# A change to a kernel

A Trainium2 kernel in Tile for eight cores. Each change is traced through the code before it is run; then its result is given, and at the end why.

## The kernel

This version passes the check below.

~~~python
import numpy as np
import concourse.bass as bass
import concourse.tile as tile
from concourse import mybir
from concourse.kernels.custom_comms.mesh import tile_mesh_allgather_device
BF = mybir.dt.bfloat16
F32 = mybir.dt.float32
ALU = mybir.AluOpType
ACTF = mybir.ActivationFunctionType
X = mybir.AxisListType.X
L = 37
NB = 8
T = NB * L
TP = 100
NT = 3
NTOK = TP * NT
A_POS = (1, 3, 5, 7)
def input_shard_spec():
    return {"x": (("core_a", "core_b", "hbm"), None, None, None)}
def kernel(tc: tile.TileContext, ins: dict, outs: list) -> None:
    nc = tc.nc
    out = outs[0]
    x = ins["x"]
    consts = np.zeros((128, 128 + 2), np.float32)
    consts[:, :128] = np.eye(128)
    cpos = np.arange(128)
    consts[:, 128] = ((cpos // 16) % 2 == 0)
    consts[:, 129] = ((cpos // 16) % 2 == 1)
    ind = np.zeros((2, NTOK), np.float32)
    for t in range(T):
        ind[1 if t % L == 0 else 0, t] = 1.0
    consts_d = nc.inline_tensor(consts, name="consts_tab")
    ind_d = nc.inline_tensor(ind, name="ind_tab")
    from contextlib import ExitStack
    with ExitStack() as es:
        wp = es.enter_context(tc.sbuf_pool(name="wp", bufs=1))
        sp = es.enter_context(tc.sbuf_pool(name="sp", bufs=1))
        hp = es.enter_context(tc.sbuf_pool(name="hp", bufs=1))
        dp = es.enter_context(tc.tile_pool(name="dp", bufs=1, space=bass.MemoryType.DRAM))
        pp = es.enter_context(tc.psum_pool(name="pp", bufs=1))
        def bank(shape, dtype, name):
            return pp.tile(shape, dtype, name=name, tag="w", bufs=6)
        xs = sp.tile([96, 3, 768], BF, name="xs")
        xv = x.rearrange("b c (k r) w -> b k c (r w)", r=8)
        for b in range(NB):
            eng = nc.sync if b % 2 == 0 else nc.scalar
            eng.dma_start(out=xs[b * 12:(b + 1) * 12], in_=xv[b])
        tokw = sp.tile([128, 768], BF, name="tokw")
        nc.scalar.dma_start(out=tokw[:], in_=ins["L0_tok_w"][:, :])
        ctab = sp.tile([128, 130], F32, name="ctab")
        nc.sync.dma_start(out=ctab[:], in_=consts_d[:, :])
        idb = sp.tile([128, 128], BF, name="idb")
        nc.vector.tensor_copy(idb[:], ctab[:, 0:128])
        idf = ctab[:, 0:128]
        indt = sp.tile([2, NTOK], BF, name="indt")
        nc.gpsimd.dma_start(out=indt[:], in_=ind_d[:, :])
        bc2 = sp.tile([2, 128], BF, name="bc2")
        nc.gpsimd.dma_start(out=bc2[0:1], in_=ins["L0_tok_b"][None, :])
        nc.gpsimd.dma_start(out=bc2[1:2], in_=ins["cls_tok"][0])
        wq = sp.tile([128, 128], BF, name="wq")
        wk = sp.tile([128, 128], BF, name="wk")
        wv = sp.tile([128, 128], BF, name="wv")
        wd = sp.tile([128, 128], BF, name="wd")
        nc.gpsimd.dma_start(out=wq[:], in_=ins["L0_attn_Wq"][:, :])
        nc.gpsimd.dma_start(out=wk[:], in_=ins["L0_attn_Wk"][:, :])
        mw = sp.tile([16, 128], BF, name="mw")
        nc.gpsimd.dma_start(out=mw[0:8], in_=ins["L0_attn_mixing"][:, :])
        nc.gpsimd.dma_start(out=mw[8:16], in_=ins["L0_attn_Wb"][:, :])
        nc.gpsimd.dma_start(out=wv[:], in_=ins["L0_attn_Wv"][:, :])
        nc.gpsimd.dma_start(out=wd[:], in_=ins["L0_attn_Wd"][:, :])
        bd = sp.tile([1, 128], BF, name="bd")
        nc.gpsimd.dma_start(out=bd[:], in_=ins["L0_attn_bd"][None, :])
        gt = sp.tile([128, 72], F32, name="gt")
        nc.gpsimd.dma_start(out=gt[:, 0:8], in_=ins["L0_ffn_g1"][:, :])
        nc.gpsimd.dma_start(out=gt[:, 8:72].rearrange("d (g e) -> d g e", g=8), in_=ins["L0_ffn_g2"].rearrange("g d e -> d g e"))
        b1n = sp.tile([64, 256], BF, name="b1n")
        nc.gpsimd.dma_start(out=b1n[:], in_=ins["L0_ffn_b1"].rearrange("g e h -> (g e) h"))
        b2n = sp.tile([64, 128], BF, name="b2n")
        nc.gpsimd.dma_start(out=b2n[:], in_=ins["L0_ffn_b2"].rearrange("g e h -> (g e) h"))
        w1s, w2s = [], []
        for g in range(8):
            w1 = wp.tile([128, 8, 256], BF, name=f"w1_{g}")
            nc.sync.dma_start(out=w1[:], in_=ins["L0_ffn_W1"][g].rearrange("e d h -> d e h"))
            w2 = wp.tile([128, 8, 2, 128], BF, name=f"w2_{g}")
            nc.sync.dma_start(out=w2[:], in_=ins["L0_ffn_W2"][g].rearrange("e (p j) d -> p e j d", j=2))
            w1s.append(w1)
            w2s.append(w2)
        ones = sp.tile([1, 128], BF, name="ones")
        nc.vector.memset(ones[:], 1.0)
        epst = sp.tile([128, 1], F32, name="epst")
        nc.vector.memset(epst[:], 1e-5)
        pw = bank([128, 6, 128], BF, "pw")
        for k in range(6):
            nc.tensor.transpose(pw[:, k, :], tokw[:, k * 128:(k + 1) * 128], idb[:])
        wT = sp.tile([128, 6, 128], BF, name="wT")
        nc.vector.tensor_copy(wT[:], pw[:])
        pm = bank([128, 16], BF, "pm")
        nc.tensor.transpose(pm[:], mw[:], idb[0:16, 0:16])
        mwT = sp.tile([128, 16], F32, name="mwT")
        nc.vector.tensor_scalar(mwT[:], pm[:], 0.25, None, op0=ALU.mult)
        wkm = sp.tile([128, 8, 128], BF, name="wkm")
        for h in range(8):
            nc.vector.tensor_scalar(wkm[:, h, :], wk[:], mwT[:, h:h + 1], None, op0=ALU.mult)
        M = sp.tile([128, 8, 128], BF, name="M")
        for i in range(2):
            pM = bank([128, 4, 128], F32, f"pM{i}")
            nc.tensor.matmul(pM[:], lhsT=wq[:], rhs=wkm[:, i * 4:(i + 1) * 4, :], start=True, stop=True)
            nc.vector.tensor_copy(M[:, i * 4:(i + 1) * 4, :], pM[:])
        pv = bank([128, 2, 128], BF, "pv")
        nc.tensor.transpose(pv[:, 0, :], wv[:], idb[:])
        nc.tensor.transpose(pv[:, 1, :], wd[:], idb[:])
        wvd = sp.tile([128, 2, 128], BF, name="wvd")
        nc.scalar.copy(wvd[:], pv[:])
        pT = sp.tile([128, 6, NTOK], BF, name="pT")
        nc.gpsimd.memset(pT[:], 0.0)
        xr = sp.tile([96, 3, 6, 8, 16], BF, name="xr")
        for c in range(3):
            nc.vector.tensor_copy(xr[:, c], xs[:, c].rearrange("p (i w j) -> p w i j", i=8, w=6))
            pt = bank([128, 6, 96], BF, f"pt{c}")
            for w in range(6):
                nc.tensor.transpose(pt[:, w, :], xr[:, c, w].rearrange("p i j -> p (i j)"), idb[0:96, 0:96])
            ptv = pt.rearrange("p w (b k s) -> p s b k w", b=8, s=2)
            for s in range(2):
                for bh in range(2):
                    bs = slice(bh * 4, bh * 4 + 4)
                    dst = pT[:, c * 2 + s, bh * 4 * L:(bh * 4 + 4) * L].rearrange("p (b l) -> p b l", l=L)[:, :, 1:37].rearrange("p b (k w) -> p b k w", w=6)
                    if bh == 0:
                        nc.vector.tensor_copy(dst, ptv[:, s, bs])
                    else:
                        nc.scalar.copy(dst, ptv[:, s, bs])
        h_ps = pp.tile([TP, NT, 128], F32, name="h_ps", tag="h", bufs=1)
        first = True
        for j in range(NT):
            ts = slice(j * TP, (j + 1) * TP)
            for k in range(6):
                nc.tensor.matmul(h_ps[:, j, :], lhsT=pT[:, k, ts], rhs=wT[:, k, :], start=first, stop=False, skip_group_check=True)
                first = False
            nc.tensor.matmul(h_ps[:, j, :], lhsT=indt[:, ts], rhs=bc2[:], start=False, stop=True, skip_group_check=True)
        def layernorm(outs_, name):
            st = sp.tile([TP, NT, 6], F32, name=name + "st")
            mv = sp.tile([TP, NT, 2], F32, name=name + "mv")
            lv = sp.tile([TP, NT], F32, name=name + "lv")
            rs = sp.tile([TP, NT], F32, name=name + "rs")
            for j in range(NT):
                nc.vector.bn_stats(st[:, j, :], h_ps[:, j, :])
                nc.vector.bn_aggr(mv[:, j, :], st[:, j, :])
            nc.scalar.activation(lv[:], mv[:, :, 1], ACTF.Ln, bias=epst[0:TP, :])
            nc.scalar.activation(rs[:], lv[:], ACTF.Exp, scale=-0.5)
            for j in range(NT):
                nc.vector.tensor_scalar(outs_[:, j, :], h_ps[:, j, :], mv[:, j, 0:1], rs[:, j:j + 1], op0=ALU.subtract, op1=ALU.mult)
        xn = sp.tile([TP, NT, 128], BF, name="xn")
        layernorm(xn, "l1")
        pxt = bank([128, NT, TP], BF, "pxt")
        for j in range(NT):
            nc.tensor.transpose(pxt[:, j, :], xn[:, j, :], idb[0:TP, 0:TP])
        xnT = sp.tile([128, NTOK], BF, name="xnT")
        nc.vector.tensor_copy(xnT[:], pxt.rearrange("p j t -> p (j t)"))
        AT = sp.tile([128, NB * 8 * L + 4], BF, name="AT")
        nc.gpsimd.memset(AT[:, NB * 8 * L:], 0.0)
        ATv = AT[:, 0:NB * 8 * L].rearrange("p (b h l) -> p b h l", b=NB, h=8)
        for h in range(8):
            pA = bank([128, T], F32, f"pA{h}")
            nc.tensor.matmul(pA[:], lhsT=M[:, h, :], rhs=xnT[:, 0:T], start=True, stop=True)
            pAv = pA.rearrange("p (b l) -> p b l", b=NB)
            if h % 2 == 0:
                nc.vector.tensor_scalar(ATv[:, :, h, :], pAv, mwT[:, 8 + h:9 + h], None, op0=ALU.add)
            else:
                nc.scalar.activation(ATv[:, :, h, :], pAv, ACTF.Identity, bias=mwT[:, 8 + h:9 + h])
        vs = sp.tile([L, NB, 128], BF, name="vs")
        for gi in range(2):
            pvv = bank([L, 4, 128], F32, f"pvv{gi}")
            for b in range(4):
                bb = gi * 4 + b
                nc.tensor.matmul(pvv[:, b, :], lhsT=xnT[:, bb * L:(bb + 1) * L], rhs=wvd[:, 0, :], start=True, stop=True)
            nc.scalar.copy(vs[:, gi * 4:gi * 4 + 4, :], pvv[:])
        PT = sp.tile([L, NB, 3 * 100], BF, name="PT")
        ctxT = sp.tile([128, NTOK], BF, name="ctxT")
        nc.gpsimd.memset(ctxT[:, T:], 0.0)
        for gi in range(2):
            pS = bank([100, 12, L], F32, f"pS{gi}")
            for b in range(4):
                bb = gi * 4 + b
                for ch in range(3):
                    o = bb * 8 * L + ch * 100
                    nc.tensor.matmul(pS[:, b * 3 + ch, :], lhsT=AT[:, o:o + 100], rhs=xnT[:, bb * L:(bb + 1) * L], start=True, stop=True)
            mx = sp.tile([100, 12], F32, name=f"mx{gi}")
            nc.vector.tensor_reduce(mx[:], pS[:], axis=X, op=ALU.max)
            sb = sp.tile([100, 12, L], F32, name=f"sb{gi}")
            nc.vector.tensor_tensor(sb[:], pS[:], mx.unsqueeze(2).to_broadcast([100, 12, L]), op=ALU.subtract)
            ex = sp.tile([100, 12, L], F32, name=f"ex{gi}")
            nc.scalar.activation(ex[:], sb[:], ACTF.Exp)
            sm = sp.tile([100, 12], F32, name=f"sm{gi}")
            nc.vector.tensor_reduce(sm[:], ex[:], axis=X, op=ALU.add)
            rc = sp.tile([100, 12], F32, name=f"rc{gi}")
            nc.vector.reciprocal(rc[:], sm[:])
            P = sp.tile([100, 12, L], BF, name=f"P{gi}")
            nc.vector.tensor_tensor(P[:], ex[:], rc.unsqueeze(2).to_broadcast([100, 12, L]), op=ALU.mult)
            for hb in range(2):
                pPT = bank([L, 6, 100], BF, f"pPT{gi}{hb}")
                for i in range(6):
                    nc.tensor.transpose(pPT[:, i, :], P[:, hb * 6 + i, :], idb[0:100, 0:100])
                b0 = gi * 4 + hb * 2
                dst = PT[:, b0:b0 + 2, :].rearrange("p b (c k) -> p (b c) k", c=3)
                if hb == 0:
                    nc.vector.tensor_copy(dst, pPT[:])
                else:
                    nc.scalar.copy(dst, pPT[:])
            pC = bank([128, 4, 2, L], F32, f"pC{gi}")
            for b in range(4):
                bb = gi * 4 + b
                for hp_ in range(4):
                    nc.tensor.matmul(pC[32 * hp_:32 * hp_ + 32, b], lhsT=vs[:, bb, 32 * hp_:32 * hp_ + 32],
                                     rhs=PT[:, bb, hp_ * 74:(hp_ + 1) * 74], start=True, stop=True, tile_position=(0, 32 * hp_))
            tmp = sp.tile([128, 4, L], F32, name=f"ct{gi}")
            nc.scalar.activation(tmp[:], pC[:, :, 0, :], ACTF.Copy, scale=ctab[:, 128:129])
            nc.vector.scalar_tensor_tensor(ctxT[:, gi * 4 * L:(gi * 4 + 4) * L].rearrange("p (b l) -> p b l", b=4),
                                           pC[:, :, 1, :], ctab[:, 129:130], tmp[:], op0=ALU.mult, op1=ALU.add)
        for j in range(NT):
            ts = slice(j * TP, (j + 1) * TP)
            nc.tensor.matmul(h_ps[:, j, :], lhsT=ctxT[:, ts], rhs=wvd[:, 1, :], start=False, stop=False, skip_group_check=True)
            nc.tensor.matmul(h_ps[:, j, :], lhsT=ones[:, 0:TP], rhs=bd[:], start=False, stop=True, skip_group_check=True)
        xf = sp.tile([TP, NT, 128], F32, name="xf")
        layernorm(xf, "l2")
        pxf = bank([128, NT, TP], F32, "pxf")
        for j in range(NT):
            nc.tensor.transpose(pxf[:, j, :], xf[:, j, :], idf[0:TP, 0:TP])
        xfT = sp.tile([128, NTOK], F32, name="xfT")
        xtT = sp.tile([128, NTOK], BF, name="xtT")
        nc.vector.tensor_copy(xtT[:], pxf.rearrange("p j t -> p (j t)"))
        nc.scalar.copy(xfT[:], pxf.rearrange("p j t -> p (j t)"))
        pl = bank([TP, NT, 72], F32, "pl")
        for j in range(NT):
            nc.tensor.matmul(pl[:, j, :], lhsT=xfT[:, j * TP:(j + 1) * TP], rhs=gt[:], start=True, stop=True)
        R = NT * 9
        def rt(name, shape=(TP, R, 8)):
            return sp.tile(list(shape), F32, name=name)
        def bc8(ap):
            return ap.unsqueeze(2).to_broadcast([TP, R, 8])
        plv = pl.rearrange("p j (r e) -> p (j r) e", e=8)
        m1, lz, ez, nz, m2, sel, cu, den, rden = rt("m1", (TP, R)), rt("lz"), rt("ez"), rt("nz"), rt("m2", (TP, R)), rt("sel"), rt("cu"), rt("den", (TP, R)), rt("rden", (TP, R))
        nc.vector.tensor_reduce(m1[:], plv, axis=X, op=ALU.max)
        nc.vector.tensor_tensor(lz[:], plv, bc8(m1[:]), op=ALU.subtract)
        nc.scalar.activation(ez[:], lz[:], ACTF.Exp)
        nc.vector.tensor_scalar(nz[:], lz[:], 0.0, -1e30, op0=ALU.is_ge, op1=ALU.mult)
        nc.vector.tensor_tensor(nz[:], nz[:], lz[:], op=ALU.add)
        nc.vector.tensor_reduce(m2[:], nz[:], axis=X, op=ALU.max)
        nc.vector.tensor_tensor(sel[:], lz[:], bc8(m2[:]), op=ALU.is_ge)
        nc.vector.tensor_tensor(cu[:], sel[:], ez[:], op=ALU.mult)
        nc.vector.tensor_reduce(den[:], cu[:], axis=X, op=ALU.add)
        nc.vector.reciprocal(rden[:], den[:])
        c1 = rt("c1", (TP, NT, 8))
        cv = cu.rearrange("p (j r) e -> p j r e", j=NT)
        rv = rden.rearrange("p (j r) -> p j r", j=NT)
        nc.vector.tensor_tensor(c1[:], cv[:, :, 0, :], rv[:, :, 0:1].to_broadcast([TP, NT, 8]), op=ALU.mult)
        nc.vector.tensor_tensor(c1[:], c1[:], rv[:, :, 1:9], op=ALU.mult)
        cg = sp.tile([TP, NT, 8, 8], BF, name="cg")
        for j in range(NT):
            nc.vector.tensor_tensor(cg[:, j], cv[:, j, 1:9, :], c1[:, j].unsqueeze(2).to_broadcast([TP, 8, 8]), op=ALU.mult)
        pcT = bank([64, NT, TP], BF, "pcT")
        for j in range(NT):
            nc.tensor.transpose(pcT[:, j, :], cg[:, j].rearrange("p g e -> p (g e)"), idb[0:TP, 0:TP])
        cT = sp.tile([64, NTOK], BF, name="cT")
        nc.vector.tensor_copy(cT[:], pcT.rearrange("p j t -> p (j t)"))
        cd = dp.tile([64, T], BF, name="cd")
        nc.sync.dma_start(out=cd[:], in_=cT[:, 0:T])
        cbc = []
        for g in range(8):
            cb = wp.tile([128, 8, T], BF, name=f"cb{g}")
            nc.sync.dma_start(out=cb[:], in_=cd[g * 8:(g + 1) * 8, :].partition_broadcast(128))
            cbc.append(cb)
        pb = bank([128, 2, 64], BF, "pb")
        b1v = b1n.rearrange("e (p j) -> e j p", j=2)
        for j in range(2):
            nc.tensor.transpose(pb[:, j, :], b1v[:, j, :], idb[0:64, 0:64])
        b1T = sp.tile([128, 2, 64], F32, name="b1T")
        nc.vector.tensor_copy(b1T[:], pb[:])
        nb1 = sp.tile([128, 64], F32, name="nb1")
        nc.vector.tensor_scalar(nb1[:], pb[:, 1, :], -1.0, None, op0=ALU.mult)
        b1b = sp.tile([128, 64], BF, name="b1b")
        nc.vector.tensor_copy(b1b[:], pb[:, 1, :])
        BT = sp.tile([128, 8, 8], BF, name="BT")
        nc.gpsimd.memset(BT[:], 0.0)
        y_ps = pp.tile([128, T], F32, name="y_ps", tag="y", bufs=1)
        started = False
        for g in range(8):
            w1v = w1s[g].rearrange("d e (p j) -> d e j p", j=2)
            for e in range(8):
                hb = hp.tile([128, 2, T], BF, name="hb", tag="hb", bufs=10)
                hg = hp.tile([128, 2, T], BF, name="hg", tag="hg", bufs=4)
                useA = e in A_POS
                for j in range(2):
                    z = bank([128, T], F32, "z")
                    nc.tensor.matmul(z[:], lhsT=w1v[:, e, j, :], rhs=xtT[:, 0:T], start=True, stop=True)
                    if j == 1 and useA:
                        nc.vector.scalar_tensor_tensor(hg[:, 1, :], z[:], nb1[:, g * 8 + e:g * 8 + e + 1], cbc[g][:, e, :], op0=ALU.max, op1=ALU.mult)
                    else:
                        nc.scalar.activation(hb[:, j, :], z[:], ACTF.Relu, bias=b1T[:, j, g * 8 + e:g * 8 + e + 1])
                if useA:
                    nc.vector.tensor_tensor(hg[:, 0, :], hb[:, 0, :], cbc[g][:, e, :], op=ALU.mult)
                else:
                    nc.vector.tensor_tensor(hg[:], hb[:], cbc[g][:, e, :].unsqueeze(1).to_broadcast([128, 2, T]), op=ALU.mult)
                for j in range(2):
                    nc.tensor.matmul(y_ps[:], lhsT=w2s[g][:, e, j, :], rhs=hg[:, j, :], start=not started, stop=False, skip_group_check=True)
                    started = True
            pB = bank([128, 8], F32, "pB")
            for e in A_POS:
                nc.tensor.matmul(pB[:, e:e + 1], lhsT=w2s[g][:, e, 1, :], rhs=b1b[:, g * 8 + e:g * 8 + e + 1], start=True, stop=True)
            nc.scalar.copy(BT[:, g, 1::2], pB[:, 1::2])
        pBT = bank([64, 128], BF, "pBT")
        nc.tensor.transpose(pBT[:], BT.rearrange("p g e -> p (g e)"), idb[:])
        Bm = sp.tile([64, 128], BF, name="Bm")
        nc.vector.tensor_tensor(Bm[:], pBT[:], b2n[:], op=ALU.add)
        nc.tensor.matmul(y_ps[:], lhsT=Bm[:], rhs=cT[:, 0:T], start=False, stop=True, skip_group_check=True)
        yT = sp.tile([128, NTOK], BF, name="yT")
        nc.gpsimd.memset(yT[:, T:], 0.0)
        nc.vector.tensor_copy(yT[:, 0:T], y_ps[:])
        mine = sp.tile([128, NT, 128], BF, name="mine")
        nc.gpsimd.memset(mine[:], 0.0)
        for j in range(NT):
            nc.tensor.matmul(h_ps[:, j, :], lhsT=yT[:, j * TP:(j + 1) * TP], rhs=idb[:], start=False, stop=True, skip_group_check=True)
        nc.vector.tensor_copy(mine[0:TP], h_ps[:])
        every = wp.tile([128, 8, NT * 128], BF, name="every")
        tile_mesh_allgather_device(tc, every[:], mine.rearrange("p j d -> p (j d)"), "R p f -> S p R f", replica_groups=[list(range(8))])
        ov = out.rearrange("(r b) l d -> r (b l) d", r=8)
        ev = every.rearrange("p r (j d) -> p r j d", j=NT)
        for j in range(NT):
            n = TP if j < NT - 1 else T - 2 * TP
            eng = nc.sync if j != 1 else nc.scalar
            eng.dma_start(out=ov[:, j * TP:j * TP + n, :].rearrange("r p d -> p r d"), in_=ev[0:n, :, j, :])
~~~

## The check

Each version is built for the chip and then run in the instruction-level simulator with its race detector on. The run must end, and the outputs must be finite and agree with the reference within bounds. A version can fail by a data race, a semaphore race, a deadlock, NaN or inf, wrong values, a read of memory that it has not written, or a refusal by the build. The simulator fills memory that was never written with NaN and refuses most reads of bytes that still belong to an earlier tile. Tile gives a tile its slot at its first write; tiles of one tag take their slots in the order in which the code first writes them, while other ready work may be reordered; a deadlock over slots is found when the kernel is built.

## Change 1, to the kernel above

~~~diff
--- before.py
+++ after.py
@@ -1,6 +1,7 @@
 import numpy as np
 import concourse.bass as bass
 import concourse.tile as tile
+import ml_dtypes
 from concourse import mybir
 from concourse.kernels.custom_comms.mesh import tile_mesh_allgather_device
 BF = mybir.dt.bfloat16
@@ -14,23 +15,21 @@
 TP = 100
 NT = 3
 NTOK = TP * NT
-A_POS = (1, 3, 5, 7)
+LAG = 12
+NPRE = 5
 def input_shard_spec():
     return {"x": (("core_a", "core_b", "hbm"), None, None, None)}
 def kernel(tc: tile.TileContext, ins: dict, outs: list) -> None:
     nc = tc.nc
     out = outs[0]
     x = ins["x"]
-    consts = np.zeros((128, 128 + 2), np.float32)
+    consts = np.zeros((128, 128), np.float32)
     consts[:, :128] = np.eye(128)
-    cpos = np.arange(128)
-    consts[:, 128] = ((cpos // 16) % 2 == 0)
-    consts[:, 129] = ((cpos // 16) % 2 == 1)
     ind = np.zeros((2, NTOK), np.float32)
     for t in range(T):
         ind[1 if t % L == 0 else 0, t] = 1.0
-    consts_d = nc.inline_tensor(consts, name="consts_tab")
-    ind_d = nc.inline_tensor(ind, name="ind_tab")
+    consts_d = nc.inline_tensor(consts.astype(ml_dtypes.bfloat16), name="consts_tab")
+    ind_d = nc.inline_tensor(ind.astype(ml_dtypes.bfloat16), name="ind_tab")
     from contextlib import ExitStack
     with ExitStack() as es:
         wp = es.enter_context(tc.sbuf_pool(name="wp", bufs=1))
@@ -41,78 +40,79 @@
         def bank(shape, dtype, name):
             return pp.tile(shape, dtype, name=name, tag="w", bufs=6)
         xs = sp.tile([96, 3, 768], BF, name="xs")
-        xv = x.rearrange("b c (k r) w -> b k c (r w)", r=8)
-        for b in range(NB):
-            eng = nc.sync if b % 2 == 0 else nc.scalar
-            eng.dma_start(out=xs[b * 12:(b + 1) * 12], in_=xv[b])
+        xv = x.rearrange("b c (k r) w -> c b k (r w)", r=8)
         tokw = sp.tile([128, 768], BF, name="tokw")
+        wqk = sp.tile([128, 2, 128], BF, name="wqk")
+        wvd_in = sp.tile([128, 2, 128], BF, name="wvd_in")
         nc.scalar.dma_start(out=tokw[:], in_=ins["L0_tok_w"][:, :])
-        ctab = sp.tile([128, 130], F32, name="ctab")
-        nc.sync.dma_start(out=ctab[:], in_=consts_d[:, :])
+        for c in range(3):
+            eng = (nc.sync, nc.scalar, nc.sync)[c]
+            for b0 in range(0, 8, 8):
+                eng.dma_start(out=xs[:, c, :], in_=xv[c])
         idb = sp.tile([128, 128], BF, name="idb")
-        nc.vector.tensor_copy(idb[:], ctab[:, 0:128])
-        idf = ctab[:, 0:128]
+        nc.gpsimd.dma_start(out=idb[:], in_=consts_d[:, :])
+        mw = sp.tile([16, 128], BF, name="mw")
+        nc.gpsimd.dma_start(out=mw[0:8], in_=ins["L0_attn_mixing"][:, :])
+        nc.gpsimd.dma_start(out=mw[8:16], in_=ins["L0_attn_Wb"][:, :])
         indt = sp.tile([2, NTOK], BF, name="indt")
         nc.gpsimd.dma_start(out=indt[:], in_=ind_d[:, :])
         bc2 = sp.tile([2, 128], BF, name="bc2")
         nc.gpsimd.dma_start(out=bc2[0:1], in_=ins["L0_tok_b"][None, :])
         nc.gpsimd.dma_start(out=bc2[1:2], in_=ins["cls_tok"][0])
-        wq = sp.tile([128, 128], BF, name="wq")
-        wk = sp.tile([128, 128], BF, name="wk")
-        wv = sp.tile([128, 128], BF, name="wv")
-        wd = sp.tile([128, 128], BF, name="wd")
-        nc.gpsimd.dma_start(out=wq[:], in_=ins["L0_attn_Wq"][:, :])
-        nc.gpsimd.dma_start(out=wk[:], in_=ins["L0_attn_Wk"][:, :])
-        mw = sp.tile([16, 128], BF, name="mw")
-        nc.gpsimd.dma_start(out=mw[0:8], in_=ins["L0_attn_mixing"][:, :])
-        nc.gpsimd.dma_start(out=mw[8:16], in_=ins["L0_attn_Wb"][:, :])
-        nc.gpsimd.dma_start(out=wv[:], in_=ins["L0_attn_Wv"][:, :])
-        nc.gpsimd.dma_start(out=wd[:], in_=ins["L0_attn_Wd"][:, :])
+        nc.sync.dma_start(out=wqk[:, 0, :], in_=ins["L0_attn_Wq"][:, :])
+        nc.sync.dma_start(out=wqk[:, 1, :], in_=ins["L0_attn_Wk"][:, :])
+        nc.scalar.dma_start(out=wvd_in[:, 0, :], in_=ins["L0_attn_Wv"][:, :])
+        nc.scalar.dma_start(out=wvd_in[:, 1, :], in_=ins["L0_attn_Wd"][:, :])
         bd = sp.tile([1, 128], BF, name="bd")
         nc.gpsimd.dma_start(out=bd[:], in_=ins["L0_attn_bd"][None, :])
-        gt = sp.tile([128, 72], F32, name="gt")
-        nc.gpsimd.dma_start(out=gt[:, 0:8], in_=ins["L0_ffn_g1"][:, :])
-        nc.gpsimd.dma_start(out=gt[:, 8:72].rearrange("d (g e) -> d g e", g=8), in_=ins["L0_ffn_g2"].rearrange("g d e -> d g e"))
+        gtb = sp.tile([128, 72], BF, name="gtb")
+        nc.gpsimd.dma_start(out=gtb[:, 0:8], in_=ins["L0_ffn_g1"][:, :])
+        nc.gpsimd.dma_start(out=gtb[:, 8:72].rearrange("d (g e) -> d g e", g=8), in_=ins["L0_ffn_g2"].rearrange("g d e -> d g e"))
         b1n = sp.tile([64, 256], BF, name="b1n")
         nc.gpsimd.dma_start(out=b1n[:], in_=ins["L0_ffn_b1"].rearrange("g e h -> (g e) h"))
         b2n = sp.tile([64, 128], BF, name="b2n")
         nc.gpsimd.dma_start(out=b2n[:], in_=ins["L0_ffn_b2"].rearrange("g e h -> (g e) h"))
         w1s, w2s = [], []
         for g in range(8):
-            w1 = wp.tile([128, 8, 256], BF, name=f"w1_{g}")
-            nc.sync.dma_start(out=w1[:], in_=ins["L0_ffn_W1"][g].rearrange("e d h -> d e h"))
-            w2 = wp.tile([128, 8, 2, 128], BF, name=f"w2_{g}")
-            nc.sync.dma_start(out=w2[:], in_=ins["L0_ffn_W2"][g].rearrange("e (p j) d -> p e j d", j=2))
-            w1s.append(w1)
-            w2s.append(w2)
+            w1s.append(wp.tile([128, 8, 256], BF, name=f"w1_{g}"))
+            w2s.append(wp.tile([128, 8, 2, 128], BF, name=f"w2_{g}"))
+        nc.scalar.preload_act_table_set("natural_log_exp_and_others")
         ones = sp.tile([1, 128], BF, name="ones")
         nc.vector.memset(ones[:], 1.0)
         epst = sp.tile([128, 1], F32, name="epst")
         nc.vector.memset(epst[:], 1e-5)
+        pT = sp.tile([128, 6, NTOK], BF, name="pT")
+        nc.vector.memset(pT[:, :, 0:T].rearrange("p k (b l) -> p k b l", l=L)[:, :, :, 0], 0.0)
+        nc.vector.memset(pT[:, :, T:], 0.0)
+        onesE = sp.tile([128, 2, 2, 16], BF, name="onesE")
+        nc.vector.memset(onesE[:], 0.0)
+        nc.vector.memset(onesE[:, 0, 0, :], 1.0)
+        nc.vector.memset(onesE[:, 1, 1, :], 1.0)
+        xnT = sp.tile([128, 7 * L + 64 + 1], BF, name="xnT")
+        nc.vector.memset(xnT[:, T:], 0.0)
+        AT = sp.tile([128, NB * 8 * L + 4], BF, name="AT")
+        nc.vector.memset(AT[:, NB * 8 * L:], 0.0)
+        ctxT = sp.tile([128, NTOK], BF, name="ctxT")
+        nc.vector.memset(ctxT[:, T:], 0.0)
+        vm = sp.tile([128, 2, 4, 4, 2, 16], BF, name="vm")
+        nc.vector.memset(vm[:], 0.0)
+        yT = sp.tile([128, NTOK], BF, name="yT")
+        nc.vector.memset(yT[:, T:], 0.0)
+        mine = sp.tile([128, NT, 128], BF, name="mine")
+        nc.vector.memset(mine[:], 0.0)
+        nc.gpsimd.memset(w1s[0][:, 0, 0:1], 0.0)
+        for g in range(8):
+            nc.sync.dma_start(out=w1s[g][:], in_=ins["L0_ffn_W1"][g].rearrange("e d h -> d e h"))
+            nc.sync.dma_start(out=w2s[g][:], in_=ins["L0_ffn_W2"][g].rearrange("e (p j) d -> p e j d", j=2))
+        idf = sp.tile([128, 128], F32, name="idf")
+        nid = sp.tile([100, 100], BF, name="nid")
+        nc.vector.tensor_copy(idf[:], idb[:])
+        nc.vector.tensor_scalar(nid[:], idb[0:100, 0:100], -1.0, None, op0=ALU.mult)
         pw = bank([128, 6, 128], BF, "pw")
         for k in range(6):
             nc.tensor.transpose(pw[:, k, :], tokw[:, k * 128:(k + 1) * 128], idb[:])
         wT = sp.tile([128, 6, 128], BF, name="wT")
-        nc.vector.tensor_copy(wT[:], pw[:])
-        pm = bank([128, 16], BF, "pm")
-        nc.tensor.transpose(pm[:], mw[:], idb[0:16, 0:16])
-        mwT = sp.tile([128, 16], F32, name="mwT")
-        nc.vector.tensor_scalar(mwT[:], pm[:], 0.25, None, op0=ALU.mult)
-        wkm = sp.tile([128, 8, 128], BF, name="wkm")
-        for h in range(8):
-            nc.vector.tensor_scalar(wkm[:, h, :], wk[:], mwT[:, h:h + 1], None, op0=ALU.mult)
-        M = sp.tile([128, 8, 128], BF, name="M")
-        for i in range(2):
-            pM = bank([128, 4, 128], F32, f"pM{i}")
-            nc.tensor.matmul(pM[:], lhsT=wq[:], rhs=wkm[:, i * 4:(i + 1) * 4, :], start=True, stop=True)
-            nc.vector.tensor_copy(M[:, i * 4:(i + 1) * 4, :], pM[:])
-        pv = bank([128, 2, 128], BF, "pv")
-        nc.tensor.transpose(pv[:, 0, :], wv[:], idb[:])
-        nc.tensor.transpose(pv[:, 1, :], wd[:], idb[:])
-        wvd = sp.tile([128, 2, 128], BF, name="wvd")
-        nc.scalar.copy(wvd[:], pv[:])
-        pT = sp.tile([128, 6, NTOK], BF, name="pT")
-        nc.gpsimd.memset(pT[:], 0.0)
+        nc.scalar.copy(wT[:], pw[:])
         xr = sp.tile([96, 3, 6, 8, 16], BF, name="xr")
         for c in range(3):
             nc.vector.tensor_copy(xr[:, c], xs[:, c].rearrange("p (i w j) -> p w i j", i=8, w=6))
@@ -124,19 +124,29 @@
                 for bh in range(2):
                     bs = slice(bh * 4, bh * 4 + 4)
                     dst = pT[:, c * 2 + s, bh * 4 * L:(bh * 4 + 4) * L].rearrange("p (b l) -> p b l", l=L)[:, :, 1:37].rearrange("p b (k w) -> p b k w", w=6)
-                    if bh == 0:
+                    if s == 0:
                         nc.vector.tensor_copy(dst, ptv[:, s, bs])
                     else:
                         nc.scalar.copy(dst, ptv[:, s, bs])
         h_ps = pp.tile([TP, NT, 128], F32, name="h_ps", tag="h", bufs=1)
         first = True
-        for j in range(NT):
-            ts = slice(j * TP, (j + 1) * TP)
-            for k in range(6):
+        for k in range(6):
+            for j in range(NT):
+                ts = slice(j * TP, (j + 1) * TP)
                 nc.tensor.matmul(h_ps[:, j, :], lhsT=pT[:, k, ts], rhs=wT[:, k, :], start=first, stop=False, skip_group_check=True)
                 first = False
-            nc.tensor.matmul(h_ps[:, j, :], lhsT=indt[:, ts], rhs=bc2[:], start=False, stop=True, skip_group_check=True)
-        def layernorm(outs_, name):
+        for j in range(NT):
+            nc.tensor.matmul(h_ps[:, j, :], lhsT=indt[:, j * TP:(j + 1) * TP], rhs=bc2[:], start=False, stop=True, skip_group_check=True)
+        pm = bank([128, 16], BF, "pm")
+        nc.tensor.transpose(pm[:], mw[:], idb[0:16, 0:16])
+        mwT = sp.tile([128, 16], F32, name="mwT")
+        wkm = sp.tile([128, 8, 128], BF, name="wkm")
+        M = sp.tile([128, 8, 128], BF, name="M")
+        wvd = sp.tile([128, 2, 128], BF, name="wvd")
+        pv = bank([128, 2, 128], BF, "pv")
+        nc.tensor.transpose(pv[:, 0, :], wvd_in[:, 0, :], idb[:])
+        nc.tensor.transpose(pv[:, 1, :], wvd_in[:, 1, :], idb[:])
+        def layernorm(outs_, name, mid=None):
             st = sp.tile([TP, NT, 6], F32, name=name + "st")
             mv = sp.tile([TP, NT, 2], F32, name=name + "mv")
             lv = sp.tile([TP, NT], F32, name=name + "lv")
@@ -146,17 +156,24 @@
                 nc.vector.bn_aggr(mv[:, j, :], st[:, j, :])
             nc.scalar.activation(lv[:], mv[:, :, 1], ACTF.Ln, bias=epst[0:TP, :])
             nc.scalar.activation(rs[:], lv[:], ACTF.Exp, scale=-0.5)
+            if mid is not None:
+                mid()
             for j in range(NT):
                 nc.vector.tensor_scalar(outs_[:, j, :], h_ps[:, j, :], mv[:, j, 0:1], rs[:, j:j + 1], op0=ALU.subtract, op1=ALU.mult)
+        nc.vector.tensor_scalar(mwT[:], pm[:], 0.25, None, op0=ALU.mult)
+        for h in range(8):
+            nc.gpsimd.tensor_scalar(wkm[:, h, :], wqk[:, 1, :], mwT[:, h:h + 1], None, op0=ALU.mult)
+        for i in range(2):
+            pM = bank([128, 4, 128], F32, f"pM{i}")
+            nc.tensor.matmul(pM[:], lhsT=wqk[:, 0, :], rhs=wkm[:, i * 4:(i + 1) * 4, :], start=True, stop=True)
+            nc.scalar.copy(M[:, i * 4:(i + 1) * 4, :], pM[:])
+        nc.scalar.copy(wvd[:], pv[:])
         xn = sp.tile([TP, NT, 128], BF, name="xn")
         layernorm(xn, "l1")
         pxt = bank([128, NT, TP], BF, "pxt")
         for j in range(NT):
             nc.tensor.transpose(pxt[:, j, :], xn[:, j, :], idb[0:TP, 0:TP])
-        xnT = sp.tile([128, NTOK], BF, name="xnT")
-        nc.vector.tensor_copy(xnT[:], pxt.rearrange("p j t -> p (j t)"))
-        AT = sp.tile([128, NB * 8 * L + 4], BF, name="AT")
-        nc.gpsimd.memset(AT[:, NB * 8 * L:], 0.0)
+        nc.vector.tensor_copy(xnT[:, 0:T], pxt.rearrange("p j t -> p (j t)")[:, 0:T])
         ATv = AT[:, 0:NB * 8 * L].rearrange("p (b h l) -> p b h l", b=NB, h=8)
         for h in range(8):
             pA = bank([128, T], F32, f"pA{h}")
@@ -166,59 +183,68 @@
                 nc.vector.tensor_scalar(ATv[:, :, h, :], pAv, mwT[:, 8 + h:9 + h], None, op0=ALU.add)
             else:
                 nc.scalar.activation(ATv[:, :, h, :], pAv, ACTF.Identity, bias=mwT[:, 8 + h:9 + h])
-        vs = sp.tile([L, NB, 128], BF, name="vs")
-        for gi in range(2):
-            pvv = bank([L, 4, 128], F32, f"pvv{gi}")
-            for b in range(4):
-                bb = gi * 4 + b
-                nc.tensor.matmul(pvv[:, b, :], lhsT=xnT[:, bb * L:(bb + 1) * L], rhs=wvd[:, 0, :], start=True, stop=True)
-            nc.scalar.copy(vs[:, gi * 4:gi * 4 + 4, :], pvv[:])
-        PT = sp.tile([L, NB, 3 * 100], BF, name="PT")
-        ctxT = sp.tile([128, NTOK], BF, name="ctxT")
-        nc.gpsimd.memset(ctxT[:, T:], 0.0)
-        for gi in range(2):
-            pS = bank([100, 12, L], F32, f"pS{gi}")
-            for b in range(4):
-                bb = gi * 4 + b
+        pvv = bank([128, 4, 128], F32, "pvv")
+        for b in range(8):
+            o = 64 * (b % 2)
+            nc.tensor.matmul(pvv[o:o + 64, b // 2, :], lhsT=xnT[:, b * L:b * L + 64], rhs=wvd[:, 0, :], start=True, stop=True, tile_position=(0, o))
+        mxs, PTs = [], []
+        pSs, pSTs = [], []
+        for i in range(4):
+            pS = bank([100, 6, L], F32, f"pS{i}")
+            for q in range(6):
+                b, ch = 2 * i + q // 3, q % 3
+                o = b * 8 * L + ch * 100
+                nc.tensor.matmul(pS[:, q, :], lhsT=AT[:, o:o + 100], rhs=xnT[:, b * L:(b + 1) * L], start=True, stop=True)
+            mx = sp.tile([100, 6], BF, name=f"mx{i}")
+            nc.vector.tensor_reduce(mx[:], pS[:], axis=X, op=ALU.max)
+            mxs.append(mx)
+        pvw = pvv.rearrange("p i (h two c) -> p i h two c", two=2, c=16)
+        nc.scalar.copy(vm[:, 0, :, :, 0, :], pvw[:, :, :, 0, :])
+        nc.scalar.copy(vm[:, 1, :, :, 1, :], pvw[:, :, :, 1, :])
+        pC = pp.tile([128, NB, L], F32, name="pC", tag="y", bufs=1)
+        pD = bank([128, NB, L], F32, "pD")
+        for i in range(4):
+            pST = bank([128, 8 * L], F32, f"pST{i}")
+            for u in range(2):
+                b, o = 2 * i + u, 64 * u
+                nc.tensor.matmul(pST[o:o + 64, :], lhsT=xnT[:, b * L:b * L + 64], rhs=AT[:, b * 8 * L:(b + 1) * 8 * L], start=True, stop=False, tile_position=(0, o), skip_group_check=True)
+            for u in range(2):
+                o = 64 * u
                 for ch in range(3):
-                    o = bb * 8 * L + ch * 100
-                    nc.tensor.matmul(pS[:, b * 3 + ch, :], lhsT=AT[:, o:o + 100], rhs=xnT[:, bb * L:(bb + 1) * L], start=True, stop=True)
-            mx = sp.tile([100, 12], F32, name=f"mx{gi}")
-            nc.vector.tensor_reduce(mx[:], pS[:], axis=X, op=ALU.max)
-            sb = sp.tile([100, 12, L], F32, name=f"sb{gi}")
-            nc.vector.tensor_tensor(sb[:], pS[:], mx.unsqueeze(2).to_broadcast([100, 12, L]), op=ALU.subtract)
-            ex = sp.tile([100, 12, L], F32, name=f"ex{gi}")
-            nc.scalar.activation(ex[:], sb[:], ACTF.Exp)
-            sm = sp.tile([100, 12], F32, name=f"sm{gi}")
-            nc.vector.tensor_reduce(sm[:], ex[:], axis=X, op=ALU.add)
-            rc = sp.tile([100, 12], F32, name=f"rc{gi}")
-            nc.vector.reciprocal(rc[:], sm[:])
-            P = sp.tile([100, 12, L], BF, name=f"P{gi}")
-            nc.vector.tensor_tensor(P[:], ex[:], rc.unsqueeze(2).to_broadcast([100, 12, L]), op=ALU.mult)
-            for hb in range(2):
-                pPT = bank([L, 6, 100], BF, f"pPT{gi}{hb}")
-                for i in range(6):
-                    nc.tensor.transpose(pPT[:, i, :], P[:, hb * 6 + i, :], idb[0:100, 0:100])
-                b0 = gi * 4 + hb * 2
-                dst = PT[:, b0:b0 + 2, :].rearrange("p b (c k) -> p (b c) k", c=3)
-                if hb == 0:
-                    nc.vector.tensor_copy(dst, pPT[:])
-                else:
-                    nc.scalar.copy(dst, pPT[:])
-            pC = bank([128, 4, 2, L], F32, f"pC{gi}")
-            for b in range(4):
-                bb = gi * 4 + b
-                for hp_ in range(4):
-                    nc.tensor.matmul(pC[32 * hp_:32 * hp_ + 32, b], lhsT=vs[:, bb, 32 * hp_:32 * hp_ + 32],
-                                     rhs=PT[:, bb, hp_ * 74:(hp_ + 1) * 74], start=True, stop=True, tile_position=(0, 32 * hp_))
-            tmp = sp.tile([128, 4, L], F32, name=f"ct{gi}")
-            nc.scalar.activation(tmp[:], pC[:, :, 0, :], ACTF.Copy, scale=ctab[:, 128:129])
-            nc.vector.scalar_tensor_tensor(ctxT[:, gi * 4 * L:(gi * 4 + 4) * L].rearrange("p (b l) -> p b l", b=4),
-                                           pC[:, :, 1, :], ctab[:, 129:130], tmp[:], op0=ALU.mult, op1=ALU.add)
+                    n = 100 if ch < 2 else 96
+                    nc.tensor.matmul(pST[o:o + 64, ch * 100:ch * 100 + n], lhsT=mxs[i][:, u * 3 + ch:u * 3 + ch + 1].to_broadcast([100, 64]), rhs=nid[:, 0:n], start=False, stop=ch == 2, tile_position=(0, o), skip_group_check=True)
+            PT = sp.tile([128, 8, L], BF, name=f"PT{i}")
+            nc.scalar.activation(PT[:], pST.rearrange("p (h l) -> p h l", h=8), ACTF.Exp)
+            PTs.append(PT)
+        for i in range(4):
+            for u in range(2):
+                b, o = 2 * i + u, 64 * u
+                for which in range(2):
+                    for hq in range(4):
+                        for par in range(2):
+                            if which == 0:
+                                lt = vm[o:o + L, par, i, hq].rearrange("p a c -> p (a c)")
+                            else:
+                                lt = onesE[o:o + L, par].rearrange("p a c -> p (a c)")
+                            nc.tensor.matmul((pC, pD)[which][32 * hq:32 * hq + 32, b, :], lhsT=lt, rhs=PTs[i][o:o + L, 2 * hq + par, :],
+                                             start=par == 0, stop=par == 1, tile_position=(o, 32 * hq), skip_group_check=True)
+        rD = sp.tile([128, T], F32, name="rD")
+        for i in range(2):
+            cs = slice(i * T // 2, (i + 1) * T // 2)
+            nc.vector.reciprocal(rD[:, cs], pD.rearrange("p b l -> p (b l)")[:, cs])
+            nc.vector.tensor_tensor(ctxT[:, cs], pC.rearrange("p b l -> p (b l)")[:, cs], rD[:, cs], op=ALU.mult)
         for j in range(NT):
             ts = slice(j * TP, (j + 1) * TP)
-            nc.tensor.matmul(h_ps[:, j, :], lhsT=ctxT[:, ts], rhs=wvd[:, 1, :], start=False, stop=False, skip_group_check=True)
-            nc.tensor.matmul(h_ps[:, j, :], lhsT=ones[:, 0:TP], rhs=bd[:], start=False, stop=True, skip_group_check=True)
+            nc.tensor.matmul(h_ps[:, j, :], lhsT=ones[:, 0:TP], rhs=bd[:], start=False, stop=False, skip_group_check=True)
+            nc.tensor.matmul(h_ps[:, j, :], lhsT=ctxT[:, ts], rhs=wvd[:, 1, :], start=False, stop=True, skip_group_check=True)
+        gt = sp.tile([128, 72], F32, name="gt")
+        nc.gpsimd.tensor_copy(gt[:], gtb[:])
+        pb = bank([128, 2, 64], BF, "pb")
+        b1v = b1n.rearrange("e (p j) -> e j p", j=2)
+        for j in range(2):
+            nc.tensor.transpose(pb[:, j, :], b1v[:, j, :], idb[0:64, 0:64])
+        b1T = sp.tile([128, 2, 64], F32, name="b1T")
+        nc.scalar.copy(b1T[:], pb[:])
         xf = sp.tile([TP, NT, 128], F32, name="xf")
         layernorm(xf, "l2")
         pxf = bank([128, NT, TP], F32, "pxf")
@@ -226,8 +252,8 @@
             nc.tensor.transpose(pxf[:, j, :], xf[:, j, :], idf[0:TP, 0:TP])
         xfT = sp.tile([128, NTOK], F32, name="xfT")
         xtT = sp.tile([128, NTOK], BF, name="xtT")
-        nc.vector.tensor_copy(xtT[:], pxf.rearrange("p j t -> p (j t)"))
-        nc.scalar.copy(xfT[:], pxf.rearrange("p j t -> p (j t)"))
+        nc.vector.tensor_copy(xfT[:], pxf.rearrange("p j t -> p (j t)"))
+        nc.scalar.copy(xtT[:], pxf.rearrange("p j t -> p (j t)"))
         pl = bank([TP, NT, 72], F32, "pl")
         for j in range(NT):
             nc.tensor.matmul(pl[:, j, :], lhsT=xfT[:, j * TP:(j + 1) * TP], rhs=gt[:], start=True, stop=True)
@@ -236,14 +262,29 @@
             return sp.tile(list(shape), F32, name=name)
         def bc8(ap):
             return ap.unsqueeze(2).to_broadcast([TP, R, 8])
+        order = [(g, e) for g in range(8) for e in range(8)]
+        hbs = {}
+        def layer1(k, dve=True):
+            g, e = order[k]
+            hb = hp.tile([128, 2, T], BF, name="hb", tag="hb", bufs=LAG + 4)
+            hbs[k] = hb
+            w1v = w1s[g].rearrange("d e (p j) -> d e j p", j=2)
+            for j in range(2):
+                z = bank([128, T], F32, "z")
+                nc.tensor.matmul(z[:], lhsT=w1v[:, e, j, :], rhs=xtT[:, 0:T], start=True, stop=True)
+                bias = b1T[:, j, g * 8 + e:g * 8 + e + 1]
+                if dve and j == 1 and e % 2 == 1:
+                    nc.vector.tensor_scalar(hb[:, j, :], z[:], bias, 0.0, op0=ALU.add, op1=ALU.max)
+                else:
+                    nc.scalar.activation(hb[:, j, :], z[:], ACTF.Relu, bias=bias)
         plv = pl.rearrange("p j (r e) -> p (j r) e", e=8)
-        m1, lz, ez, nz, m2, sel, cu, den, rden = rt("m1", (TP, R)), rt("lz"), rt("ez"), rt("nz"), rt("m2", (TP, R)), rt("sel"), rt("cu"), rt("den", (TP, R)), rt("rden", (TP, R))
+        m1, lz, ez, u2, m2, sel, cu, den, rden = rt("m1", (TP, R)), rt("lz"), rt("ez"), rt("u2"), rt("m2", (TP, R)), rt("sel"), rt("cu"), rt("den", (TP, R)), rt("rden", (TP, R))
         nc.vector.tensor_reduce(m1[:], plv, axis=X, op=ALU.max)
         nc.vector.tensor_tensor(lz[:], plv, bc8(m1[:]), op=ALU.subtract)
         nc.scalar.activation(ez[:], lz[:], ACTF.Exp)
-        nc.vector.tensor_scalar(nz[:], lz[:], 0.0, -1e30, op0=ALU.is_ge, op1=ALU.mult)
-        nc.vector.tensor_tensor(nz[:], nz[:], lz[:], op=ALU.add)
-        nc.vector.tensor_reduce(m2[:], nz[:], axis=X, op=ALU.max)
+        nc.vector.tensor_scalar(u2[:], lz[:], 0.0, -1e30, op0=ALU.is_ge, op1=ALU.mult)
+        nc.vector.tensor_tensor(u2[:], u2[:], lz[:], op=ALU.add)
+        nc.vector.tensor_reduce(m2[:], u2[:], axis=X, op=ALU.max)
         nc.vector.tensor_tensor(sel[:], lz[:], bc8(m2[:]), op=ALU.is_ge)
         nc.vector.tensor_tensor(cu[:], sel[:], ez[:], op=ALU.mult)
         nc.vector.tensor_reduce(den[:], cu[:], axis=X, op=ALU.add)
@@ -256,6 +297,8 @@
         cg = sp.tile([TP, NT, 8, 8], BF, name="cg")
         for j in range(NT):
             nc.vector.tensor_tensor(cg[:, j], cv[:, j, 1:9, :], c1[:, j].unsqueeze(2).to_broadcast([TP, 8, 8]), op=ALU.mult)
+        for k in range(NPRE):
+            layer1(k, dve=False)
         pcT = bank([64, NT, TP], BF, "pcT")
         for j in range(NT):
             nc.tensor.transpose(pcT[:, j, :], cg[:, j].rearrange("p g e -> p (g e)"), idb[0:TP, 0:TP])
@@ -268,54 +311,26 @@
             cb = wp.tile([128, 8, T], BF, name=f"cb{g}")
             nc.sync.dma_start(out=cb[:], in_=cd[g * 8:(g + 1) * 8, :].partition_broadcast(128))
             cbc.append(cb)
-        pb = bank([128, 2, 64], BF, "pb")
-        b1v = b1n.rearrange("e (p j) -> e j p", j=2)
-        for j in range(2):
-            nc.tensor.transpose(pb[:, j, :], b1v[:, j, :], idb[0:64, 0:64])
-        b1T = sp.tile([128, 2, 64], F32, name="b1T")
-        nc.vector.tensor_copy(b1T[:], pb[:])
-        nb1 = sp.tile([128, 64], F32, name="nb1")
-        nc.vector.tensor_scalar(nb1[:], pb[:, 1, :], -1.0, None, op0=ALU.mult)
-        b1b = sp.tile([128, 64], BF, name="b1b")
-        nc.vector.tensor_copy(b1b[:], pb[:, 1, :])
-        BT = sp.tile([128, 8, 8], BF, name="BT")
-        nc.gpsimd.memset(BT[:], 0.0)
         y_ps = pp.tile([128, T], F32, name="y_ps", tag="y", bufs=1)
-        started = False
-        for g in range(8):
-            w1v = w1s[g].rearrange("d e (p j) -> d e j p", j=2)
-            for e in range(8):
-                hb = hp.tile([128, 2, T], BF, name="hb", tag="hb", bufs=10)
-                hg = hp.tile([128, 2, T], BF, name="hg", tag="hg", bufs=4)
-                useA = e in A_POS
-                for j in range(2):
-                    z = bank([128, T], F32, "z")
-                    nc.tensor.matmul(z[:], lhsT=w1v[:, e, j, :], rhs=xtT[:, 0:T], start=True, stop=True)
-                    if j == 1 and useA:
-                        nc.vector.scalar_tensor_tensor(hg[:, 1, :], z[:], nb1[:, g * 8 + e:g * 8 + e + 1], cbc[g][:, e, :], op0=ALU.max, op1=ALU.mult)
-                    else:
-                        nc.scalar.activation(hb[:, j, :], z[:], ACTF.Relu, bias=b1T[:, j, g * 8 + e:g * 8 + e + 1])
-                if useA:
-                    nc.vector.tensor_tensor(hg[:, 0, :], hb[:, 0, :], cbc[g][:, e, :], op=ALU.mult)
-                else:
-                    nc.vector.tensor_tensor(hg[:], hb[:], cbc[g][:, e, :].unsqueeze(1).to_broadcast([128, 2, T]), op=ALU.mult)
-                for j in range(2):
-                    nc.tensor.matmul(y_ps[:], lhsT=w2s[g][:, e, j, :], rhs=hg[:, j, :], start=not started, stop=False, skip_group_check=True)
-                    started = True
-            pB = bank([128, 8], F32, "pB")
-            for e in A_POS:
-                nc.tensor.matmul(pB[:, e:e + 1], lhsT=w2s[g][:, e, 1, :], rhs=b1b[:, g * 8 + e:g * 8 + e + 1], start=True, stop=True)
-            nc.scalar.copy(BT[:, g, 1::2], pB[:, 1::2])
-        pBT = bank([64, 128], BF, "pBT")
-        nc.tensor.transpose(pBT[:], BT.rearrange("p g e -> p (g e)"), idb[:])
-        Bm = sp.tile([64, 128], BF, name="Bm")
-        nc.vector.tensor_tensor(Bm[:], pBT[:], b2n[:], op=ALU.add)
-        nc.tensor.matmul(y_ps[:], lhsT=Bm[:], rhs=cT[:, 0:T], start=False, stop=True, skip_group_check=True)
-        yT = sp.tile([128, NTOK], BF, name="yT")
-        nc.gpsimd.memset(yT[:, T:], 0.0)
+        nc.tensor.matmul(y_ps[:], lhsT=b2n[:], rhs=cT[:, 0:T], start=True, stop=False, skip_group_check=True)
+        def layer2(k):
+            g, e = order[k]
+            hb = hbs.pop(k)
+            hg = hp.tile([128, 2, T], BF, name="hg", tag="hg", bufs=4)
+            cb = cbc[g][:, e, :]
+            if e % 2 == 0:
+                nc.vector.tensor_tensor(hg[:], hb[:], cb.unsqueeze(1).to_broadcast([128, 2, T]), op=ALU.mult)
+            else:
+                nc.gpsimd.tensor_tensor(hg[:, 0, :], hb[:, 0, :], cb, op=ALU.mult)
+                nc.vector.tensor_tensor(hg[:, 1, :], hb[:, 1, :], cb, op=ALU.mult)
+            for j in (1, 0):
+                nc.tensor.matmul(y_ps[:], lhsT=w2s[g][:, e, j, :], rhs=hg[:, j, :], start=False, stop=k == 63 and j == 0, skip_group_check=True)
+        for k in range(NPRE, 64 + LAG):
+            if k < 64:
+                layer1(k)
+            if k >= LAG:
+                layer2(k - LAG)
         nc.vector.tensor_copy(yT[:, 0:T], y_ps[:])
-        mine = sp.tile([128, NT, 128], BF, name="mine")
-        nc.gpsimd.memset(mine[:], 0.0)
         for j in range(NT):
             nc.tensor.matmul(h_ps[:, j, :], lhsT=yT[:, j * TP:(j + 1) * TP], rhs=idb[:], start=False, stop=True, skip_group_check=True)
         nc.vector.tensor_copy(mine[0:TP], h_ps[:])
~~~

### Trace

1. Hunks in order.
 - Constants: the mask columns go, the tables become bf16, `LAG = 12` and `NPRE = 5` arrive.
 - Loads: `xs` by channel; Wq/Wk/Wv/Wd through sync and scalar into `wqk` and `wvd_in`; gates into bf16 `gtb`; FFN weight loads move behind a one-column memset of `w1s[0]`.
 - Memsets of `pT`, `onesE`, `xnT` (now 324 wide), `AT`, `ctxT`, `vm`, `yT`, `mine`; new `idf`, `nid`.
 - Embedding: k outside j; `pm` and `pv` (tag "w") are written later; `wkm` on GpSimd.
 - Attention: `pvv` on 128 partitions, four `pS`, four `pST`, `PT`, then `pC` (tag "y") and `pD` (tag "w") from row offsets 0 and 64; division through `rD`.
 - `pb` moves up, `gt` is copied, the `xfT`/`xtT` engines swap.
 - MoE: `layer1`/`layer2` with a lag; `hb` 16 slots, `hg` 4; `b2n` now opens `y_ps`.

2. Do the new loads cover their tiles? `xs[:, c, :]` is 96 x 768, and `xv[c]` is 8 x 12 x 768: 73728 elements each, in order b, k, (r w), so partition b*12+k matches the old layout. The ranks differ; whether the builder accepts that is not on the page. The Q/K/V/D weights now travel on HWDGE, which cannot cast. `tokw` was already loaded into BF through `nc.scalar`, but the dtype of `Wq` is not printed.

3. Is `pT` wholly written before the embedding matmuls? Column 0 of each 37 is zeroed by the first memset and 296..299 by the second. The copies into `[:, :, 1:37]` fill the rest for all six k = 2c+s. In `h_ps`, only (k=0, j=0) has start. It clears the bank's bits over four quadrants (100 rows); j=1 and j=2 then find clear bits and overwrite, and k=1 adds. The 1536-byte row fits the bank, and the sums stay right.

4. Padded key reads: for b=7, `xnT[:, b * L:b * L + 64]` is columns 259..322 of 324. The copy fills 0..295 and the memset 296..323. For b=0, rows 37..63 hold batch 1's tokens: finite, and later excluded by `o:o + L`. The last `AT` slice starts at 7*296+200 = 2272 and ends at 2372, the exact width, with its four tail columns zeroed.

5. Is the max subtraction correct? `pS` row p of (b, ch) is query ch*100+p. The broadcast `mx` column times `nid` gives -mx[q] on all 64 key rows. For ch=2, n=96 gives columns 200..295, ending at 296. The start matmul set the bits on all 296 columns in quadrants 0-1 for u=0 and 2-3 for u=1, so neither start clears the other's bits, and the start=False writes add. `mx` is bf16, but the same rounded value sits in numerator and denominator, so it cancels. It is a max and sums nothing, though the builder's check is not printed.

6. Head layout: `vm[:, 0, :, :, 0, :]` takes even heads in a=0 and `vm[:, 1, :, :, 1, :]` odd heads in a=1; the memset leaves the other halves zero. Output partition 32*hq+16*par+c equals head*16+c. For each (b, hq), par=0 starts and par=1 adds in the same columns. The next start in that quadrant clears only bits, after the previous pair is finished. `onesE` yields the matching denominators, so no zero reaches `reciprocal`. `pC` times `rD` has only one PSUM input. The column halves are 0..147 and 148..295.

7. Bank slots: six "w", one "h", one "y" make eight. `pD` is first written after `pST3`, so it takes no slot before the `pST` chain. `pvv` is released by the two scalar copies, which depend on nothing later. `pC` is released by the `ctxT` products before `y_ps` is first written. `pv` waits for a scalar copy placed after the `pM` copies: pm, pv, pM0 and pM1 occupy four of six. No slot cycle appears.

8. MoE pipeline: k=0..4 are written first; at k=12 layer1(12) runs before layer2(0), so 13 `hb` are live of 16. In the middle, k=40, layer2(28) frees one per trip. The last trips, k=64..75, only drain 52..63. `hg` halves are written by GpSimd and Vector, both SBUF, and each half is read by its own matmul. `b2n` has K=64 and starts `y_ps`; 128 further matmuls add, and stop falls at k=63, j=0. Dropping the `-b1` trick with `BT` is consistent, because odd experts now apply bias and max directly.

9. Which row tiles write one PSUM bank? The matmul reads `PTs[i][o:o + L, ...]` with `tile_position=(o, 32 * hq)` and writes `(pC, pD)[which][32 * hq:32 * hq + 32, b, :]`. First trip, b=0: o=0, K=37, row strips 0-63, quadrant hq of `pC`, then of `pD`. Next, b=1: o=64, row strips 64-127, the same quadrant hq of the same `pC` bank at columns 37..73. Last, i=3: b=6 from row 0, b=7 from row 64, again the same two banks. The removed code kept all `PT` and `vs` rows at partition 0.

10. Does anything order those writes? Both are TensorE, so Tile leaves only queue order between them. The Trainium skill's PSUM page says different row tiles cannot access one bank at the same time and that software must synchronise them, with a collision measured inside one bank x quadrant. Eight `pD` matmuls from row 0 lie between the last row-0 write of `pC` and the first row-64 write of it. This spaces them, and the TensorE page says matmuls start and end in program order. Start order with about 4 ns between row tiles is still no wait for the earlier write to end. No semaphore or other engine intervenes: all `PT` tiles may already be ready. The question stays open as an unordered pair.

11. Other row-tile mixes: `h_ps` and `y_ps` mix K=1, 2, 64, 100 and 128, all starting at row 0, so their strips overlap. `pvv` and `pST` use row 0 and differ only in column tile, which is permitted. The finding is confined to `pC` and `pD`.

12. Weighing: arithmetic, coverage, slots and accumulation bits hold up. What remains is the same-bank writing from row tiles 0 and 64 in `pC` and `pD`, present on every schedule and guarded only by spacing. Builder acceptance of the rank mismatch in `xs` and of the bf16 max are lesser risks. The forecast is a PSUM bank conflict; a pass remains possible if in-order matmuls count as ordered.

Verdict before the run: it fails with a data race (chance of passing: 46 in 100).

### Result

The version failed with a data race.

~~~text
concourse.bass_interp.WorkerRaceCondition: Worker process crashed during simulation: 1 (exit code 1), 2 (exit code 1), 3 (exit code 1), 4 (exit code 1), 5 (exit code 1), 6 (exit code 1), 7 (exit code 1), 8 (exit code 1)
Worker 1 raised bass_rust.PsumBankConflict: PSUM bank conflict (core 0): PE WRITE(pC_385) and the earlier PE WRITE(pC_385) both use PSUM bank 7, partitions 0-31, and nothing orders them: the earlier instruction is PE instruction #256 and engine PE is only synchronized with PE instructions through #206. PSUM collision: two Tensor Engine matmuls from different row tiles (stationary operands at SBUF partitions 0 and 64, tiling mode 64x32) write the same PSUM bank quadrant (partitions 0-31 and 0-31) without ordering. The PE array runs different row tiles of one tiling mode concurrently; on trn2 th [cut]
Prior Instruction I-432 :  PE Matmult out=[dt.float32@pC_385_set:[[296, 32], [1, 37]]] in=[dt.bfloat16@PT0_396_set+37:[[296, 37], [1, 37]], dt.bfloat16@vm_173_set+512:[[1024, 37], [1, 32]]] start_tensor_calc=False stop_tensor_calc=True tile_size=(64, 32) tile_position=(0, 0) ldweights=False  layer=timed_kernel
Current Instruction I-447 :  PE Matmult out=[dt.float32@pC_385_set+37:[[296, 32], [1, 37]]] in=[dt.bfloat16@PT0_396_set+18944:[[296, 37], [1, 37]], dt.bfloat16@vm_173_set+65536:[[1024, 37], [1, 32]]] start_tensor_calc=True stop_tensor_calc=False tile_size=(64, 32) tile_position=(64, 0) ldweights=False  layer=timed_kernel
Prior Instruction Traceback:
File "kernel.py", line 229, in kernel
nc.tensor.matmul((pC, pD)[which][32 * hq:32 * hq + 32, b, :], lhsT=lt, rhs=PTs[i][o:o + L, 2 * hq + par, :],
~~~

## Trying a fix

Steps 9 and 10 found this. I-432 writes `pC_385` from row 0 (b=0, par=1), I-447 from row 64 (b=1, par=0), both in bank 7, partitions 0-31; PE is synchronized only through #206, before #256. `pD` has the same slip, so each row tile needs its own banks.

~~~diff
--- before.py
+++ after.py
@@ -202,6 +202,9 @@
         nc.scalar.copy(vm[:, 0, :, :, 0, :], pvw[:, :, :, 0, :])
         nc.scalar.copy(vm[:, 1, :, :, 1, :], pvw[:, :, :, 1, :])
-        pC = pp.tile([128, NB, L], F32, name="pC", tag="y", bufs=1)
-        pD = bank([128, NB, L], F32, "pD")
+        pC0 = pp.tile([128, 4, L], F32, name="pC0", tag="y", bufs=1)
+        pD0 = bank([128, 4, L], F32, "pD0")
+        pC1 = bank([128, 4, L], F32, "pC1")
+        pD1 = bank([128, 4, L], F32, "pD1")
+        pCD = ((pC0, pC1), (pD0, pD1))
         for i in range(4):
             pST = bank([128, 8 * L], F32, f"pST{i}")
@@ -227,11 +230,11 @@
                             else:
                                 lt = onesE[o:o + L, par].rearrange("p a c -> p (a c)")
-                            nc.tensor.matmul((pC, pD)[which][32 * hq:32 * hq + 32, b, :], lhsT=lt, rhs=PTs[i][o:o + L, 2 * hq + par, :],
+                            nc.tensor.matmul(pCD[which][u][32 * hq:32 * hq + 32, i, :], lhsT=lt, rhs=PTs[i][o:o + L, 2 * hq + par, :],
                                              start=par == 0, stop=par == 1, tile_position=(o, 32 * hq), skip_group_check=True)
-        rD = sp.tile([128, T], F32, name="rD")
-        for i in range(2):
-            cs = slice(i * T // 2, (i + 1) * T // 2)
-            nc.vector.reciprocal(rD[:, cs], pD.rearrange("p b l -> p (b l)")[:, cs])
-            nc.vector.tensor_tensor(ctxT[:, cs], pC.rearrange("p b l -> p (b l)")[:, cs], rD[:, cs], op=ALU.mult)
+        rD = sp.tile([128, 2, 4, L], F32, name="rD")
+        ctxv = ctxT[:, 0:T].rearrange("p (i u l) -> p i u l", i=4, u=2)
+        for u in range(2):
+            nc.vector.reciprocal(rD[:, u], pCD[1][u][:])
+            nc.vector.tensor_tensor(ctxv[:, :, u, :], pCD[0][u][:], rD[:, u], op=ALU.mult)
         for j in range(NT):
             ts = slice(j * TP, (j + 1) * TP)
~~~

Rows 0 and 64 now write separate live tiles, hence separate banks, for values and denominators alike. Batch 2*i+u lands in the same `ctxT` columns as before. The new risk is slots: `pD0`, `pC1` and `pD1` hold three of the six "w" slots, while each `pST` is freed by its own Exp, so no cycle forms. The run stopped in attention, so a fault in the later MoE pipeline could still be hidden, but the trace found none there. Chance of passing: 86 in 100.

The patched version passed the check.

The run confirms that `pC0`, `pD0`, `pC1` and `pD1`, each written from one row tile, clear the conflict, and that three "w" slots are enough; the patched version was not run on a chip. It cures the fault for values and denominators alike. It costs two more live banks and trades the division by column halves for one by batch parity. The `pD` half was not tested alone. No other printed place needs mending.

## Why change 1 failed

The Trainium skill's PSUM page states the rule that decides the case, and the message repeats it: matmuls from different row tiles of one tiling mode must not write one PSUM bank quadrant unordered. Queue order, with other matmuls in between, is no such ordering. Before the change, every `vs` and `PT` row started at partition 0, so one row tile did all the writing.

Chip: not run. The page measures error 1004 at 4 or more columns, but whether writes spaced like these overlap is not settled.

The trace in hindsight. The forecast was right, by the real cause. Steps 9 and 10 decided it, and the spacing in step 10 recounts correctly.

Step 11 is false in "`h_ps` and `y_ps` mix K=1, 2, 64, 100 and 128". Neither has K=100: `h_ps` has 1, 2 and 128, `y_ps` 64 and 128. The K=100 matmuls go to `pST`, with `mxs` as the stationary operand. Its conclusion, row 0 throughout for these two, stands.

Step 2 left the rank mismatch and the unprinted dtype of `Wq` open, step 5 the bf16 max. Simulation started, so the build took them, and the patched version keeps those lines and passes. No second fault showed.

To carry over. When a change moves matmul operands to a second start partition such as 64, list for each PSUM bank quadrant the row tiles that write it. Two row tiles of one tiling mode there need an ordering beyond the TensorE queue, or to be kept apart, for instance by a bank each.
